# Slot attention with GRU updates, rotary self-attention and routed expert layer

A Trainium2 kernel in raw Bass, and a series of changes to it. Each change is traced through the code, then its result is given.

The kernel runs three slot-attention iterations over 64 context tiles, handled as 16 groups of a four-slot ring, then one rotary causal attention layer and a six-expert feed-forward layer. Matrix operands in the iterations are split into fp16 high and low parts; weight units pass through a seven-slot ring `wr` and a DRAM scratch, and context tiles pass through `cx`, `pn` and `pt`. The scalar engine squares, exponentiates and makes most high parts, the vector engine makes low parts, maxima and normalised weights, gpsimd raises row scales to a power and sums attention, the tensor engine multiplies, and the sync engine moves data. Every engine has its own instruction stream, and explicit semaphores with running counts order them, also between instructions of one engine. After the iterations the same buffers are reused; `rotate`, `head_norm` and `head_scale`, for example, work on planes of `rope_t`.

## The inputs

The reference program's inputs, by name, type and shape:

~~~text
x: float32 [1, 512, 512]
ctx_1024: float32 [1, 8192, 512]
L0_xattn_Wq: float32 [512, 512]
L0_xattn_Wk: float32 [512, 512]
L0_xattn_Wv: float32 [512, 512]
L0_xattn_gru_wi: float32 [1536, 512]
L0_xattn_gru_wh: float32 [1536, 512]
L0_xattn_gru_bi: float32 [1536]
L0_xattn_gru_bh: float32 [1536]
L0_xattn_slot_norm_w: float32 [512]
L0_xattn_input_norm_w: float32 [512]
L0_attn_w_qkv: float32 [1536, 512]
L0_attn_w_out: float32 [512, 512]
L0_attn_q_norm_w: float32 [32]
L0_attn_k_norm_w: float32 [32]
L0_ffn_proj_w: float32 [6, 512]
L0_ffn_anchors: float32 [6, 6]
L0_ffn_routing_temp: float32 []
L0_ffn_w1: float32 [6, 512, 256]
L0_ffn_w2: float32 [6, 256, 512]
~~~

## The kernel

This version passes the check below. Parts that the changes do not touch are left out, as marked.

~~~python
from contextlib import ExitStack
import numpy as np
import concourse.bass as bass
from concourse import mybir
F32 = mybir.dt.float32
F16 = mybir.dt.float16
BF16 = mybir.dt.bfloat16
ALU = mybir.AluOpType
ACT = mybir.ActivationFunctionType
AX = mybir.AxisListType
P = 128
D = 512
C = D // P
K = 512
TT = K // P
M = 8192
NT = M // P
NG = 16
RING = NT // NG
ITERS = 3
H = 16
HD = D // H
HG = H // 4
NE = 6
DE = 256
TOPK = 2
EPS = 1e-6
LN_EPS = 1e-5
QUANT_TEMP = 0.3
SCALE = float(D) ** -0.5
ATT_SCALE = float(HD) ** -0.5
S_X = 2.0 ** 10
S_A = 2.0 ** 15
S_W = 2.0 ** 15
TINY = 1e-30
QK_UNITS = C
GATE_UNITS = 6 * C
UNITS = QK_UNITS + GATE_UNITS
WRING = 7
assert UNITS % WRING == 0 and NT % RING == 0 and NG >= 3
BI, BH, WSLOT, WIN = 0, 12, 24, 28
QW, KW, TEMP, ANCH = 32, 33, 34, 35
LOWER = ANCH + 36
COS = LOWER + 36
SIN = COS + TT * HD
IDENT = SIN + TT * HD
SMALL = IDENT + P
PARTS3 = ((0, 0), (0, 1), (1, 0))
def slot_kernel(nc, x, ctx, wq, wk, wv, wi_t, wh_u, win_b, small, half, wqkv_t, wout_t, w1_t, w2,
                proj_t, out):
    stack = ExitStack()
    with stack:
        def sb(name, shape, dt=F32):
            return stack.enter_context(nc.sbuf_tensor(name, shape, dt))
        def sem(name):
            return stack.enter_context(nc.semaphore(name))
        pt_dram = nc.dram_tensor("pt_scratch", (NT, P, 2 * C * P), F16, kind="Internal").ap()
        wu_dram = nc.dram_tensor("weight_units", (UNITS, P, 2 * C * P), F16, kind="Internal").ap()
        pn = sb("pn", [P, NT * 2 * D], F16)
        pt = sb("pt", [P, RING, 2, C, P], F16)
        cx = sb("cx", [P, RING, D])
        wr = sb("wr", [P, WRING, 2, C, P], F16)
        h32 = sb("h32", [P, C, K])
        hs = sb("hs", [P, 2, C, K], F16)
        qu = sb("qu", [P, 2, C, K], F16)
        ea = sb("ea", [P, 4, K])
        ah = sb("ah", [P, 2, 2, K], F16)
        acc = sb("acc", [P, K])
        diag = sb("diag", [P, TT, P])
# ... lines 70 to 79 left out
        def pn_tile(t, part):
            return pn[:, bass.ds(t * (2 * D) + part * D, D)]
        def pn_w(t, part, c):
            return pn[:, bass.ds(t * (2 * D) + part * D + c * P, P)]
        pn32 = pn[:, :].bitcast(F32)
        def region(at, n):
            return pn32[:, at:at + n]
        base = NT * D
        GU = C * P
        pick = ea[:, 2:4].rearrange("p a k -> p (a k)")[0:NE, 0:NE * P].rearrange("p (e k) -> p e k", e=NE)
        def take(n):
            nonlocal base
            base -= n
            return region(base, n)
        w_all = take(GATE_UNITS * GU).rearrange("p (a g c e) -> p a g c e", a=C, g=6, c=C)
        wiT = take(C * 3 * D).rearrange("p (c e) -> p c e", c=C)
        wv_s = take(C * D).rearrange("p (c e) -> p c e", c=C)
# ... lines 97 to 100 left out
        x_s = take(TT * D).rearrange("p (t d) -> p t d", t=TT)
        assert base >= 4 * D
        wqkv_s = region(0, C * 3 * D).rearrange("p (c e) -> p c e", c=C)
        hw_s = region(0, 12 * K).rearrange("p (q t) -> p q t", q=12)
# ... lines 105 to 107 left out
        TAIL_W = C * 4 * D + 12 * GU + 12 * D
        TAIL_TILES = TAIL_W // D
        vals = [region(TAIL_W + i * TT * D, TT * D).rearrange("p (t d) -> p t d", t=TT) for i in range(6)]
        x1, xn, xnT, q_n, k_n, v_n = vals
        assert TAIL_W + 6 * TT * D <= NT * D
        qT = cx[:, :, :]
        kT = pt[:, :, :, :, :].bitcast(F32).rearrange("p a b c d -> p a (b c d)")
# ... lines 115 to 117 left out
        ps = [stack.enter_context(nc.psum_tensor(f"bank{i}", [P, 512], F32)) for i in range(8)]
        U = ps[0:4]
        SC = ps[4:6]
        TP = ps[6:8]
        RED, BC = ps[7], ps[7]
# ... lines 123 to 133 left out
        g_mm, g_kept = sem("g_mm"), sem("g_kept")
        gate_sq = sem("gate_sq")
        norm_sum = sem("norm_sum")
        norm_in = sem("norm_in")
        gate_sq_sum = sem("gate_sq_sum")
        scales_set = sem("scales_set")
        unit_high, unit_low = sem("unit_high"), sem("unit_low")
        unit_stored = [sem(f"unit_stored{i}") for i in range(WRING)]
        unit_in = [sem(f"unit_in{i}") for i in range(WRING)]
        unit_used = sem("unit_used")
        setup_done = sem("setup_done")
# ... lines 145 to 170 left out
        qkv_mm, qkv_kept = sem("qkv_mm"), sem("qkv_kept")
        rope_sq, head_ms, head_r, qk_set = sem("rope_sq"), sem("head_ms"), sem("head_r"), sem("qk_set")
        qk_turned, qk_kept = sem("qk_turned"), sem("qk_kept")
        s_mm, s_max, s_exp, p_set, p_turned, p_kept, pv_mm, att_kept = (
# ... lines 175 to 180 left out
        NS = len(steps)
        LEAD = 3
        LEAD_T = 3
        LEAD_S = RING
# ... lines 185 to 189 left out
        gb = sb("gb", [P, 3 * C])
        qk_rot = sem("qk_rot")
        def TPB(j):
            return j % 2
        def GB(a):
            return ps[4:8] if a % 2 == 0 else ps[0:4]
        def keep_pT(act, n):
            w = (steps[n][2] + 1) * P
            act.wait_ge(p_turned, n + 1)
            if n >= 4:
                act.wait_ge(pv_mm, n - 3)
            act.activation(pT[:, n % 4].rearrange("p b k -> p (b k)")[:, 0:w], ps[4 + n % 2][:, 0:w], ACT.Copy)\
                .then_inc(p_kept, 1)
        block = stack.enter_context(nc.Block())
        def iterations(eng, body):
            body(0, True)
            with eng.Fori(1, ITERS) as it:
                body(it, False)
        def tiles(eng, body, first=0, last=NG):
            with eng.Fori(first, last) as g:
                for j in range(RING):
                    body(g, j)
        def ahead(g, j, k):
            return g + (j + k) // RING, (j + k) % RING
        def is_first(g):
            return isinstance(g, int) and g == 0
        @block.sync
        def _(sp):
# ... lines 218 to 229 left out
            def load_ctx(g, j):
                sp.dma_start(cx[:, j, :], ctx_v[:, bass.ds((g * RING + j) * D, D)]).then_inc(ctx_in[j], 16)
            for j in range(RING):
                load_ctx(0, j)
            for u in range(UNITS):
                sp.wait_ge(unit_high, u + 1)
                sp.wait_ge(unit_low, u + 1)
                sp.dma_start(wu_dram[u], wr[:, u % WRING].rearrange("p a c e -> p (a c e)"))\
                    .then_inc(unit_stored[u % WRING], 16)
            def load_units(it, first, last):
                for u in range(first, last):
                    if is_first(it) and u < WRING:
                        for s in unit_stored:
                            sp.wait_ge(s, 16 * (UNITS // WRING))
                    else:
                        sp.wait_ge(unit_used, it * UNITS + (u - WRING + 1))
                    sp.dma_start(wr[:, u % WRING].rearrange("p a c e -> p (a c e)"), wu_dram[u])\
                        .then_inc(unit_in[u % WRING], 16)
            load_units(0, 0, QK_UNITS)
            def store_tile(g, j):
                sp.wait_ge(kept, g * RING + j + 1)
                sp.dma_start(pt_dram[bass.ds(g * RING + j, 1)].rearrange("a p n -> p (a n)"),
                             pt[:, j].rearrange("p a c e -> p (a c e)")).then_inc(stored[j], 16)
            def store_and_load(g, j):
                sp.wait_ge(part_low, g * RING + j + 1)
                load_ctx(g + 1, j)
                store_tile(g, j)
            tiles(sp, store_and_load, 0, NG - 1)
            for j in range(RING):
                store_tile(NG - 1, j)
            for s in stored:
                sp.wait_ge(s, 16 * (NG))
            load_units(0, QK_UNITS, UNITS)
            def load_pt(it, g, j):
                sp.wait_ge(scored, it * NT + (g * RING + (j + 1 - RING)))
                sp.dma_start(pt[:, j].rearrange("p a c e -> p (a c e)"),
                             pt_dram[bass.ds(g * RING + j, 1)].rearrange("a p n -> p (a n)")).then_inc(pt_in[j], 16)
            with sp.Fori(1, ITERS) as it:
                load_units(it, 0, QK_UNITS)
                tiles(sp, lambda g, j: load_pt(it, g, j))
                load_units(it, QK_UNITS, UNITS)
            for i in range(TT):
                sp.wait_ge(y_set, i + 1)
                sp.dma_start(out[0, i * P:(i + 1) * P, :], x1[:, i]).then_inc(out_stored, 16)
            sp.wait_ge(out_stored, 16 * TT)
        @block.gpsimd
        def _(pool):
            pool.memset(ones[:, :], 1.0).then_inc(ones_set, 1)
            pool.memset(st[:, 0:1], -0.5).then_inc(ones_set, 1)
            pool.memset(st[:, 1:2], EPS / S_X ** 2).then_inc(ones_set, 1)
            pool.wait_ge(ones_set, 3)
            def power(src, dst, n, done):
                pool.tensor_tensor(dst, src, st[:, 0:1].to_broadcast([P, n]), ALU.pow).then_inc(done, 1)
            pool.wait_ge(ln_stats, 1)
            power(st[:, 8:12], st[:, 12:16], 4, pool_pow)
            pool.wait_ge(norm_in, 1)
            power(st[:, 16:17], st[:, 18:19], 1, pool_pow)
            pool.wait_ge(norm_in, 2)
            power(st[:, 17:18], st[:, 19:20], 1, pool_pow)
            def iteration(it, first):
                pool.wait_ge(sum_in, it + 1)
                power(st[:, 32:36], st[:, 36:40], 4, factor)
                pool.memset(acc[:, :], 0.0).then_inc(acc_done, 1)
                def row_scale(g, j):
                    pool.wait_ge(row_sq, g * RING + j + 1)
                    pool.tensor_tensor(st[:, 44 + j:45 + j], st[:, 40 + j:41 + j], st[:, 1:2], ALU.add).then_inc(row_ms, 1)
                    pool.wait_ge(row_ms, g * RING + j + 1)
                    power(st[:, 44 + j:45 + j], st[:, 48 + j:49 + j], 1, row_r)
                def add(g, j):
                    T = it * NT + g * RING + j
                    pool.wait_ge(attn_set, T + 1)
                    pool.wait_ge(acc_done, T + it + 2)
                    pool.tensor_tensor(acc[:, :], acc[:, :], ea[:, 2 + j % 2], ALU.add).then_inc(acc_done, 1)
                def with_scale(g, j):
                    row_scale(*ahead(g, j, LEAD_S))
                    add(g, j)
                if first:
                    for j in range(LEAD_S):
                        row_scale(0, j)
                    tiles(pool, with_scale, 0, NG - 1)
                    for j in range(RING):
                        add(NG - 1, j)
                else:
                    tiles(pool, add)
            pool.sem_inc(acc_done, 1)
            pool.memset(maskb, 0.0).then_inc(mask_set, 1)
            pool.wait_ge(mask_set, 1)
            pool.affine_select(out=maskb, in_=maskb, compare_op=ALU.is_ge, fill=-1e30, base=0,
                               pattern=[[-1, P]], channel_multiplier=1).then_inc(mask_set, 1)
            iterations(pool, iteration)
            pool.wait_ge(updated, ITERS * NT)
            pool.dma_start(x1, x[0].rearrange("(t p) d -> p t d", p=P)).then_inc(x1_in, 16)
            pool.dma_start(wqkv_s, wqkv_t.rearrange("(c p) e -> p c e", p=P)).then_inc(wqkv_in, 16)
            pool.dma_start(wout_s, wout_t.rearrange("(c p) e -> p c e", p=P)).then_inc(wout_in, 16)
            pool.dma_start(w1_s, w1_t.rearrange("(c p) e -> p c e", p=P)).then_inc(w1_in, 16)
            pool.dma_start(w2_s, w2.rearrange("(q p) e -> p q e", p=P)).then_inc(w2_in, 16)
            for n in range(2):
                pool.wait_ge(ln_stats, 2 + n)
                power(st[:, 8:12], st[:, 12:16], 4, pool_pow)
                if n == 0:
                    for i in range(2 * TT):
                        pool.wait_ge(head_ms, i + 1)
                        power(rope_t[:, 5, (i % 2) * 64:(i % 2) * 64 + H], rope_t[:, 5, (i % 2) * 64 + 16:(i % 2) * 64 + 16 + H],
                              H, head_r)
        @block.scalar
        def _(act):
            def split_high(dst, src, scale, done):
                act.activation(dst, src, ACT.Copy, scale=scale).then_inc(done, 1)
            act.wait_ge(consts_in, 48)
            act.wait_ge(wqk_kept, C)
            act.activation(ea[:, :, :], wqk, ACT.Square, accum_out=st[:, 20:21]).then_inc(wqk_sq, 1)
# ... lines 341 to 343 left out
                act.wait_ge(slots_copied, c + 1)
                split_high(hs[:, 0, c], h32[:, c], S_X, slots_high)
            for n in range(3 * C):
                c, gt = n // 3, n % 3
                act.wait_ge(g_mm, n + 1)
                act.activation(w_all[:, :, 3 + gt, c, :], ps[4 + n % 4][:, :].rearrange("p (a e) -> p a e", a=C),
                               ACT.Copy, scale=sm[:, WIN + c:WIN + c + 1]).then_inc(g_kept, 1)
                if n == 5:
                    act.wait_ge(scales_set, 1)
                    for u in range(QK_UNITS):
                        split_high(wr[:, u, 0], wqk[:, :, u * P:(u + 1) * P], st[:, 24:25], unit_high)
            act.wait_ge(wh_in, 16 * C)
            act.wait_ge(g_kept, 3 * C)
            for u in range(GATE_UNITS):
                if u == 0:
                    act.wait_ge(wqk_sq, 1)
                else:
                    act.wait_ge(gate_sq, u)
                act.activation(ea[:, 0], w_all[:, u // 6, u % 6].rearrange("p c e -> p (c e)"), ACT.Square,
                               accum_out=st[:, 56 + u:57 + u]).then_inc(gate_sq, 1)
            act.wait_ge(scales_set, 2)
            for u in range(QK_UNITS, UNITS):
                g = u - QK_UNITS
                if u >= WRING:
                    act.wait_ge(unit_stored[u % WRING], 16 * (u // WRING))
                split_high(wr[:, u % WRING, 0], w_all[:, g // 6, g % 6], st[:, 26:27], unit_high)
            def iteration(it, first):
                if first:
                    act.wait_ge(slots_copied, C)
                else:
                    act.wait_ge(h_new, C * it)
                act.activation(ea[:, :, :], h32[:, :, :], ACT.Square).then_inc(slot_sq, 1)
                for f in range(C):
                    act.wait_ge(q_kept, C * it + f + 1)
                    split_high(qu[:, 0, f], ea[:, f], 1.0, q_high)
                def square(g, j):
                    act.wait_ge(ctx_in[j], 16 * g + 16)
                    act.activation(junk[:, :], cx[:, j, :], ACT.Square, scale=D ** -0.5 / S_X, accum_out=st[:, 40 + j:41 + j]).then_inc(row_sq, 1)
                def keep(g, j):
                    act.wait_ge(turned, g * RING + j + 1)
                    if not is_first(g):
                        act.wait_ge(stored[j], 16 * g)
                    act.activation(pt[:, j].rearrange("p a c e -> p (a c e)"), TP[j % 2][:, :].bitcast(F16), ACT.Copy)\
                        .then_inc(kept, 1)
                def soft(g, j):
                    act.wait_ge(nmaxed, it * NT + g * RING + j + 1)
                    act.activation(ea[:, j % 2], SC[j % 2][:, :], ACT.Exp, bias=st[:, 80 + j % 2:81 + j % 2],
                                   scale=st[:, 25:26], accum_out=st[:, 84 + j % 2:85 + j % 2]).then_inc(exped, 1)
                def high(g, j):
                    act.wait_ge(attn_set, it * NT + g * RING + j + 1)
                    act.activation(ah[:, j % 2, 0], ea[:, 2 + j % 2], ACT.Copy).then_inc(attn_high, 1)
                def plain(g, j):
                    soft(g, j)
                    high(g, j)
                def full(g, j):
                    soft(g, j)
                    square(*ahead(g, j, LEAD_S))
                    high(g, j)
                    keep(*ahead(g, j, 2))
                if first:
                    for j in range(LEAD_S):
                        if j:
                            act.wait_ge(row_sq, j)
# ... lines 407 to 409 left out
                    for j in range(RING):
                        full(0, j)
                    tiles(act, full, 1, NG - 1)
                    for j in range(RING):
                        soft(NG - 1, j)
                        high(NG - 1, j)
                        if j + 2 < RING:
                            keep(NG - 1, j + 2)
                else:
                    tiles(act, plain)
# ... lines 420 to 422 left out
                for a in range(C):
                    n = C * it + a
                    unit = it * UNITS + QK_UNITS + 6 * a
                    act.wait_ge(unit_used, unit + 4)
                    if a == 0:
# ... lines 428 to 430 left out
                    A = GB(a)
# ... lines 432 to 443 left out
            for i in range(2 * TT):
                act.wait_ge(qk_rot, i + 1)
                act.activation(rope_t[:, 3 + i % 2], rope_t[:, i % 2], ACT.Square).then_inc(rope_sq, 1)
            for n in range(NS):
# ... lines 448 to 466 left out
        def _(dve):
            count = [0]
            def step(ins):
                count[0] += 1
                ins.then_inc(vec, 1)
                dve.wait_ge(vec, count[0])
            def split_low(dst, src, scale, high, done):
                dve.scalar_tensor_tensor(dst, src, scale, high, ALU.mult, ALU.subtract).then_inc(done, 1)
# ... lines 475 to 508 left out
            dve.tensor_copy(st[:, 24:25], st[:, 18:19]).then_inc(scales_set, 1)
            for u in range(QK_UNITS):
                dve.wait_ge(unit_high, u + 1)
                split_low(wr[:, u, 1], wqk[:, :, u * P:(u + 1) * P], st[:, 24:25], wr[:, u, 0], unit_low)
            dve.wait_ge(gate_sq, GATE_UNITS)
            dve.reduce_sum(st[:, 21:22], st[:, 56:56 + GATE_UNITS], AX.X).then_inc(gate_sq_sum, 1)
            dve.wait_ge(norm_sum, 2)
            dve.tensor_scalar(st[:, 17:18], ps[0][:, 8:9], S_W ** -2, TINY, ALU.mult, ALU.add).then_inc(norm_in, 1)
# ... lines 517 to 521 left out
            dve.wait_ge(scales_set, 2)
            for u in range(QK_UNITS, UNITS):
                g = u - QK_UNITS
                dve.wait_ge(unit_high, u + 1)
                split_low(wr[:, u % WRING, 1], w_all[:, g // 6, g % 6], st[:, 26:27], wr[:, u % WRING, 0], unit_low)
            def iteration(it, first):
                def spread(n):
                    for i in range(TT):
                        dve.tensor_scalar(diag[:, i], ident, st[:, 36 + i:37 + i], None, ALU.mult).then_inc(diag_set, 1)
                    dve.wait_ge(bc_mm, 2 * it + n + 1)
                    dve.tensor_copy(rb[:, :], BC[:, :]).then_inc(bc_kept, 1)
                    dve.wait_ge(bc_kept, 2 * it + n + 1)
# ... lines 534 to 542 left out
                def prepare(g, j):
                    t = g * RING + j
                    dve.wait_ge(row_r, t + 1)
                    dve.tensor_scalar(pn_tile(t, 0), cx[:, j], st[:, 48 + j:49 + j], None, ALU.mult).then_inc(part_high, 1)
                    dve.wait_ge(part_high, t + 1)
                    split_low(pn_tile(t, 1), cx[:, j], st[:, 48 + j:49 + j], pn_tile(t, 0), part_low)
                def maximum(g, j):
                    T, b = it * NT + g * RING + j, j % 2
                    dve.wait_ge(scored, T + 1)
                    dve.reduce_max(st[:, 88 + b:89 + b], SC[b][:, :], AX.X).then_inc(maxed, 1)
                    dve.wait_ge(maxed, T + 1)
                    dve.tensor_scalar(st[:, 80 + b:81 + b], st[:, 88 + b:89 + b], st[:, 28:29], None, ALU.mult)\
                        .then_inc(nmaxed, 1)
                def weights(g, j):
                    T, b = it * NT + g * RING + j, j % 2
                    dve.wait_ge(exped, T + 1)
                    dve.reciprocal(st[:, 90 + b:91 + b], st[:, 84 + b:85 + b]).then_inc(recip, 1)
                    dve.wait_ge(recip, T + 1)
                    dve.wait_ge(acc_done, T + it + 1)
                    dve.tensor_scalar(ea[:, 2 + b], ea[:, b], st[:, 90 + b:91 + b], S_A, ALU.mult, ALU.mult)\
                        .then_inc(attn_set, 1)
                    dve.wait_ge(attn_high, T + 1)
                    dve.tensor_tensor(ah[:, b, 1], ea[:, 2 + b], ah[:, b, 0], ALU.subtract).then_inc(attn_low, 1)
                def plain(g, j):
                    maximum(g, j)
                    weights(g, j)
                def full(g, j):
                    maximum(g, j)
                    prepare(*ahead(g, j, LEAD_T))
                    weights(g, j)
                if first:
                    for j in range(LEAD_T):
                        prepare(0, j)
                    tiles(dve, full, 0, NG - 1)
                    for j in range(RING):
                        maximum(NG - 1, j)
                        if j + LEAD_T < RING:
                            prepare(NG - 1, j + LEAD_T)
                        weights(NG - 1, j)
                else:
                    tiles(dve, plain)
# ... lines 584 to 593 left out
                for a in range(C):
                    n = C * it + a
                    A = GB(a)
                    unit = it * UNITS + QK_UNITS + 6 * a
                    dve.wait_ge(unit_used, unit + 3)
                    dve.wait_ge(tanh_r, n + 1)
# ... lines 600 to 605 left out
                    dve.wait_ge(tanh_n, n + 1)
                    dve.wait_ge(tanh_z, n + 1)
                    dve.tensor_tensor(ea[:, 2], h32[:, a], ea[:, 3], ALU.subtract).then_inc(z_step, 1)
                    dve.wait_ge(z_step, 2 * n + 1)
                    dve.scalar_tensor_tensor(ea[:, 2], ea[:, 1], 1.0, ea[:, 2], ALU.add, ALU.mult).then_inc(z_step, 1)
                    dve.wait_ge(z_step, 2 * n + 2)
                    dve.scalar_tensor_tensor(h32[:, a], ea[:, 2], 0.5, ea[:, 3], ALU.mult, ALU.add).then_inc(h_new, 1)
                for c in range(C):
                    dve.wait_ge(slots_high, C * (it + 1) + c + 1)
                    split_low(hs[:, 1, c], h32[:, c], S_X, hs[:, 0, c], slots_low)
            iterations(dve, iteration)
            dve.wait_ge(x1_in, 16)
            for i in range(TT):
                dve.wait_ge(back_turned, i + 1)
                dve.tensor_tensor(x1[:, i], x1[:, i], ps[i][:, :], ALU.add).then_inc(x1_set, 1)
            dve.wait_ge(x1_set, TT)
            layer_norm(x1, xn, 4, xn_set)
            for c in range(C):
                dve.wait_ge(xn_turned, c + 1)
                dve.tensor_copy(xnT[:, c], ps[4 + c][:, :]).then_inc(xnT_set, 1)
            def rotate(n):
                i, w = n // 2, n % 2
                src = ps[(3 * i + w) % 8][:, :]
                cos = sm[:, COS + i * HD:COS + (i + 1) * HD].unsqueeze(1).to_broadcast([P, H, HD])
                sn = sm[:, SIN + i * HD:SIN + (i + 1) * HD].rearrange("p (s d) -> p s d", s=2)
                sh = src.rearrange("p (h s d) -> p h s d", h=H, s=2)
                sw = rope_t[:, 2].rearrange("p (h s d) -> p h s d", h=H, s=2)
                rot = rope_t[:, n % 2]
                dve.wait_ge(qkv_mm, 3 * i + w + 1)
                if n >= 2:
                    dve.wait_ge(qk_set, n - 1)
                dve.tensor_tensor(rot.rearrange("p (h d) -> p h d", h=H), src.rearrange("p (h d) -> p h d", h=H),
                                  cos, ALU.mult).then_inc(rope_step, 1)
                if n >= 1:
                    dve.wait_ge(qk_rot, n)
                for s in range(2):
                    dve.tensor_tensor(sw[:, :, s], sh[:, :, 1 - s], sn[:, s].unsqueeze(1).to_broadcast([P, H, HD // 2]),
                                      ALU.mult).then_inc(rope_step, 1)
                dve.wait_ge(rope_step, 3 * n + 3)
                dve.tensor_tensor(rot, rot, rope_t[:, 2], ALU.add).then_inc(qk_rot, 1)
                if w == 1:
                    dve.wait_ge(qkv_mm, 3 * i + 3)
                    dve.tensor_copy(v_n[:, i], ps[(3 * i + 2) % 8][:, :]).then_inc(qkv_kept, 1)
            def head_norm(n):
                dst, o = (q_n, k_n)[n % 2][:, n // 2], (n % 2) * 64
                ms, r = rope_t[:, 5, o:o + H], rope_t[:, 5, o + 16:o + 16 + H]
                dve.wait_ge(rope_sq, n + 1)
                dve.reduce_sum(ms, rope_t[:, 3 + n % 2].rearrange("p (h d) -> p h d", h=H), AX.X).then_inc(head_sum, 1)
                dve.wait_ge(head_sum, n + 1)
                dve.tensor_scalar(ms, ms, 1 / HD, EPS, ALU.mult, ALU.add).then_inc(head_ms, 1)
            def head_scale(n):
                dst, o = (q_n, k_n)[n % 2][:, n // 2], (n % 2) * 64
                r = rope_t[:, 5, o + 16:o + 16 + H]
                dve.wait_ge(head_r, n + 1)
                dve.tensor_tensor(dst.rearrange("p (h d) -> p h d", h=H), rope_t[:, n % 2].rearrange("p (h d) -> p h d", h=H),
                                  r.unsqueeze(2).to_broadcast([P, H, HD]), ALU.mult).then_inc(qk_set, 1)
            for n in range(2 * TT + 1):
                if n < 2 * TT:
                    if n >= 2:
                        head_scale(n - 2)
                    rotate(n)
                if n >= 1:
                    head_norm(n - 1)
            head_scale(2 * TT - 2)
# ... lines 670 to 677 left out
            def s_maximum(n):
                w = (steps[n][2] + 1) * P
                dve.wait_ge(s_mm, n + 1)
                dve.tensor_reduce(st[:, 56 + n % 4:57 + n % 4], ps[n % 4][:, 0:w], AX.X, ALU.max, negate=True).then_inc(s_max, 1)
            def s_normal(n):
                w = (steps[n][2] + 1) * P
                dve.wait_ge(s_exp, n + 1)
                step(dve.reciprocal(st[:, 72 + n % 2:73 + n % 2], st[:, 60 + n % 4:61 + n % 4]))
                dve.tensor_scalar(ea[:, n % 4, 0:w], ea[:, n % 4, 0:w], st[:, 72 + n % 2:73 + n % 2], None, ALU.mult)\
                    .then_inc(p_set, 1)
            def keep_att(hg):
                dve.wait_ge(pv_mm, 16 * hg + 16)
                dve.tensor_copy(attT[:, hg], ps[6 + hg % 2][:, :]).then_inc(att_kept, 1)
            for n in range(NS + 1):
                if n < NS:
                    s_maximum(n)
                if n >= 1:
                    s_normal(n - 1)
                if n >= 24 and (n - 24) % 16 == 0:
                    keep_att((n - 24) // 16)
            keep_att(HG - 1)
# ... lines 699 to 752 left out
        def _(pe):
            def mm(o, w, r, start=True, stop=True, **kw):
                return pe.matmul(o, w, r, start=start, stop=stop, **kw)
            def turn(o, i):
                return pe.transpose(o, i, ident)
# ... lines 758 to 762 left out
            def gate_product(n):
                c, gt = n // 3, n % 3
                if n >= 4:
                    pe.wait_ge(g_kept, n - 3)
                for k in range(C):
                    ins = mm(ps[4 + n % 4][:, :], wv_s[:, k, c * P:(c + 1) * P], wiT[:, k, gt * D:(gt + 1) * D], k == 0, k == C - 1)
                ins.then_inc(g_mm, 1)
# ... lines 770 to 791 left out
            def iteration(it, first):
                def unit_product(u, bank, move, starts, stops):
                    pe.wait_ge(unit_in[u % WRING], it * (16 * (UNITS // WRING)) + 16 * (u // WRING + 1))
                    for c in range(C):
                        for pi, (a, b) in enumerate(PARTS3):
                            ins = mm(bank[:, :], wr[:, u % WRING, a, c, :], move[:, b, c, :],
                                     starts and c == 0 and pi == 0, stops and c == C - 1 and pi == 2)
                    ins.then_inc(unit_used, 1)
                def slot_sums(col):
                    for i in range(TT):
                        cs = col(i)
                        for m, src in enumerate(cs):
                            ins = mm(RED[:, i:i + 1], src, ones[:, 0:1], m == 0, m == len(cs) - 1)
                    ins.then_inc(sum_mm, 1)
                def broadcast(n):
                    pe.wait_ge(diag_set, TT * (2 * it + n + 1))
                    mm(BC[:, :], ones[:, :], diag[:, :, :].rearrange("p a b -> p (a b)")).then_inc(bc_mm, 1)
# ... lines 809 to 819 left out
                def turn_tile(g, j):
                    t = g * RING + j
                    pe.wait_ge(part_low, t + 1)
                    for a in range(2):
                        for c in range(C):
                            ins = pe.transpose(TP[j % 2][:, :].bitcast(F16)[:, (a * C + c) * P:(a * C + c + 1) * P],
                                               pn_w(t, a, c), ident16)
                    ins.then_inc(turned, 1)
                def scores(g, j):
                    if first:
                        pe.wait_ge(kept, g * RING + j + 1)
                    else:
                        pe.wait_ge(pt_in[j], (it - 1) * (16 * NG) + (16 * g + 16))
                    for c in range(C):
                        for pi, (a, b) in enumerate(PARTS3):
                            ins = mm(SC[j % 2][:, :], pt[:, j, a, c, :], qu[:, b, c, :], c == 0 and pi == 0, c == C - 1 and pi == 2)
                    ins.then_inc(scored, 1)
                def update(g, j, last=False):
                    t = g * RING + j
                    pe.wait_ge(attn_high, it * NT + t + 1)
                    pe.wait_ge(attn_low, it * NT + t + 1)
                    for c in range(C):
                        for pi, (a, b) in enumerate(PARTS3):
                            ins = mm(U[c][:, :], pn_w(t, a, c), ah[:, j % 2, b], False, last and pi == 2, skip_group_check=True)
                    ins.then_inc(updated, 1)
                if first:
# ... lines 846 to 853 left out
                def turn_ahead(g, j):
                    pe.wait_ge(kept, g * RING + j + LEAD_T - 1)
                    turn_tile(*ahead(g, j, LEAD_T))
                def scores_ahead(g, j):
                    pe.wait_ge(exped, it * NT + g * RING + j + 1)
                    scores(*ahead(g, j, 2))
                def full(g, j):
                    update(g, j)
                    if first:
                        turn_ahead(g, j)
                    scores_ahead(g, j)
                tiles(pe, full, 0, NG - 1)
                for j in range(RING):
                    update(NG - 1, j, j == RING - 1)
                    if first and j + LEAD_T < RING:
                        turn_ahead(NG - 1, j)
                    if j + 2 < RING:
                        scores_ahead(NG - 1, j)
                pe.wait_ge(acc_done, it * NT + NT + it + 2)
                slot_sums(lambda i: [acc[:, i * P:(i + 1) * P]])
                for a in range(C):
                    B = GB(a)
                    u0 = QK_UNITS + 6 * a
                    n = C * it + a
                    if a >= 2:
# ... lines 879 to 899 left out
            def turn_xn(n):
                pe.wait_ge(xn_set, TT * (n + 1))
                for c in range(C):
                    for i in range(TT):
                        ins = turn(ps[4 + c][:, i * P:(i + 1) * P], xn[:, i, c * P:(c + 1) * P])
                    ins.then_inc(xn_turned, 1)
                pe.wait_ge(xnT_set, C * (n + 1))
            turn_xn(0)
            pe.wait_ge(wqkv_in, 16)
            for i in range(TT):
                for w in range(3):
                    n = 3 * i + w
                    if n >= 8:
                        m = n - 8
                        pe.wait_ge(qk_set, 2 * (m // 3) + min(m % 3 + 1, 2))
                        if m % 3 == 2:
                            pe.wait_ge(qkv_kept, m // 3 + 1)
                    for c in range(C):
                        ins = mm(ps[n % 8][:, :], xnT[:, c, i * P:(i + 1) * P], wqkv_s[:, c, w * D:(w + 1) * D], c == 0, c == C - 1)
                    ins.then_inc(qkv_mm, 1)
            pe.wait_ge(qk_set, 2 * TT)
            pe.wait_ge(qkv_kept, TT)
            for n in range(2 * HG):
# ... lines 923 to 929 left out
            def s_product(n):
                hg, hh, i = steps[n]
                w = (i + 1) * P
                r = slice(HD * hh, HD * hh + HD)
                if n >= 4:
                    pe.wait_ge(s_exp, n - 3)
                mm(ps[n % 4][:, 0:w], qT[r, hg, i * P:(i + 1) * P], kT[r, hg, 0:w], True, False,
                   tile_position=(HD * hh, 0), skip_group_check=True)
                mm(ps[n % 4][:, i * P:w], identb, maskb, False, True, skip_group_check=True).then_inc(s_mm, 1)
            def turn_p(n):
                i = steps[n][2]
                pe.wait_ge(p_set, n + 1)
                if n >= 2:
                    pe.wait_ge(p_kept, n - 1)
                for b in range(i + 1):
                    ins = turn(ps[4 + n % 2][:, b * P:(b + 1) * P], ea[:, n % 4, b * P:(b + 1) * P])
                ins.then_inc(p_turned, 1)
            def pv(n):
                hg, hh, i = steps[n]
                pe.wait_ge(p_kept, n + 1)
                if hg >= 2 and hh == 0 and i == 0:
                    pe.wait_ge(att_kept, hg - 1)
                for b in range(i + 1):
                    ins = mm(ps[6 + hg % 2][HD * hh:HD * hh + HD, i * P:(i + 1) * P],
                             v_n[:, b, (4 * hg + hh) * HD:(4 * hg + hh + 1) * HD], pT[:, n % 4, b], b == 0, b == i,
                             tile_position=(0, HD * hh), skip_group_check=True)
                ins.then_inc(pv_mm, 1)
# ... lines 957 to 978 left out
            def hidden(q):
                if q >= 2:
                    pe.wait_ge(h_act, q - 1)
                for c in range(C):
                    ins = mm(ps[4 + q % 2][:, :], w1_s[:, c, q * P:(q + 1) * P], xnT[:, c, :], c == 0, c == C - 1)
                ins.then_inc(h_mm, 1)
            def weight_rows(e):
                if e >= 2:
                    pe.wait_ge(hw_set, 2 * (e - 1))
                mm(ps[6 + e % 2][:, :], pick[:, e], rb[0:NE, :]).then_inc(wb_mm, 1)
            def expert_out(q):
                pe.wait_ge(hw_set, q + 1)
                for i in range(TT):
                    ins = mm(ps[i][:, :], hw_s[:, q, i * P:(i + 1) * P], w2_s[:, q, :], q == 0, q == 11)
                    if q == 11:
                        ins.then_inc(y_mm, 1)
            hidden(0)
            hidden(1)
            pe.wait_ge(w_set, 1)
            for i in range(TT):
                ins = pe.transpose(ps[6][0:NE, i * P:(i + 1) * P], rope_t[:, 2, 64 + i * NE:64 + (i + 1) * NE], ident)
            ins.then_inc(w_turned, 1)
            pe.wait_ge(wT_kept, 1)
            pe.wait_ge(pick_set, 1)
            weight_rows(0)
            weight_rows(1)
            for q in range(12):
                if q + 2 < 12:
                    hidden(q + 2)
                if q % 2 == 1 and q // 2 + 2 < NE:
                    weight_rows(q // 2 + 2)
                expert_out(q)
_INS = ['x', 'ctx', 'wq', 'wk', 'wv', 'wi_t', 'wh_u', 'win_b', 'small', 'half', 'wqkv_t', 'wout_t', 'w1_t', 'w2', 'proj_t']
def layouts(x, ctx_1024, L0_xattn_Wq, L0_xattn_Wk, L0_xattn_Wv, L0_xattn_gru_wi, L0_xattn_gru_wh,
            L0_xattn_gru_bi, L0_xattn_gru_bh, L0_xattn_slot_norm_w, L0_xattn_input_norm_w, L0_attn_w_qkv,
            L0_attn_w_out, L0_attn_q_norm_w, L0_attn_k_norm_w, L0_ffn_proj_w, L0_ffn_anchors,
            L0_ffn_routing_temp, L0_ffn_w1, L0_ffn_w2):
    f = lambda a: np.asarray(a)
    cols = lambda a, n: f(a).reshape(n, P).T
    rows = lambda a: np.broadcast_to(f(a).reshape(1, -1), (P, f(a).size))
    half = HD // 2
    inv = (1.0 / np.float32(10000.0) ** (np.arange(half, dtype=np.float32) * np.float32(2.0) / np.float32(HD))).astype(np.float32)
    ang = np.arange(K, dtype=np.float32)[:, None] * inv[None, :]
    cos, sin = np.cos(ang), np.sin(ang)
    by_tile = lambda a: a.reshape(TT, P, HD).transpose(1, 0, 2).reshape(P, TT * HD)
    cos = by_tile(np.concatenate([cos, cos], axis=1).astype(np.float32))
    sin = by_tile(np.concatenate([-sin, sin], axis=1).astype(np.float32))
    lower = rows(np.tril(np.ones((NE, NE), np.float32), -1))
    small = np.concatenate([
        cols(L0_xattn_gru_bi, 12), cols(L0_xattn_gru_bh, 12), cols(L0_xattn_slot_norm_w, C), cols(L0_xattn_input_norm_w, C),
        np.tile(f(L0_attn_q_norm_w), 4)[:, None], np.tile(f(L0_attn_k_norm_w), 4)[:, None], rows(L0_ffn_routing_temp),
        rows(L0_ffn_anchors), lower, cos, sin, np.eye(P, dtype=np.float32)], axis=1)
    wh_u = f(L0_xattn_gru_wh).reshape(3, C, P, C, P).transpose(4, 1, 0, 3, 2)
    return {
        "x": f(x), "ctx": f(ctx_1024), "wq": f(L0_xattn_Wq), "wk": f(L0_xattn_Wk), "wv": f(L0_xattn_Wv),
        "wi_t": f(L0_xattn_gru_wi).T, "wh_u": wh_u, "win_b": rows(L0_xattn_input_norm_w), "small": small,
        "half": np.concatenate([np.eye(P), np.zeros((P, P))], axis=1).astype(np.float16),
        "wqkv_t": f(L0_attn_w_qkv).T, "wout_t": f(L0_attn_w_out).T,
        "w1_t": f(L0_ffn_w1).transpose(1, 0, 2).reshape(D, NE * DE), "w2": f(L0_ffn_w2).reshape(NE * DE, D),
        "proj_t": f(L0_ffn_proj_w).reshape(NE, C, P).transpose(2, 1, 0).reshape(P, C * NE),
    }
def kernel(**inputs):
    import concourse.bacc as _bacc
    from concourse.bass_utils import run_bass_kernel_spmd as _run
    nc = _bacc.Bacc("TRN2", target_bir_lowering=False, num_devices=1)
    arrays, args = {}, []
    laid = layouts(**inputs)
    for name in _INS:
        a = np.ascontiguousarray(laid[name])
        arrays[f"in_{name}"] = a
        args.append(nc.dram_tensor(f"in_{name}", a.shape, mybir.dt.from_np(a.dtype), kind="ExternalInput").ap())
    args.append(nc.dram_tensor("out_0", (1, K, D), F32, kind="ExternalOutput").ap())
    slot_kernel(nc, *args)
    r = _run(nc, [arrays], core_ids=[0])
    return r.results[0]["out_0"]
~~~

## The check

Each version is built for the chip and then run in the instruction-level simulator with its race detector on. The run must end, and the outputs must be finite and agree with the reference within bounds. A version can fail by a data race (a PSUM bank conflict among them), a semaphore race, a deadlock, NaN or inf, wrong values, a read of memory that it has not written, or a refusal by the build. The simulator fills memory that was never written with NaN and refuses most reads of bytes that still belong to an earlier tile.

## Change 1, to the kernel above

~~~diff
--- before.py
+++ after.py
@@ -301,13 +301,15 @@
                     pool.wait_ge(acc_done, T + it + 2)
                     pool.tensor_tensor(acc[:, :], acc[:, :], ea[:, 2 + j % 2], ALU.add).then_inc(acc_done, 1)
                 def with_scale(g, j):
-                    row_scale(*ahead(g, j, LEAD_S))
+                    row_scale(*ahead(g, j, LEAD_T))
                     add(g, j)
                 if first:
-                    for j in range(LEAD_S):
+                    for j in range(LEAD_T):
                         row_scale(0, j)
                     tiles(pool, with_scale, 0, NG - 1)
                     for j in range(RING):
+                        if j + LEAD_T < RING:
+                            row_scale(NG - 1, j + LEAD_T)
                         add(NG - 1, j)
                 else:
                     tiles(pool, add)
~~~

The change makes gpsimd's `row_scale` run `LEAD_T` tiles ahead of `add` instead of `LEAD_S`, and issues the remaining tile's `row_scale` inside the last group's loop. Two things are to be checked: whether each of the `NT` tiles gets `row_scale` exactly once and in order, and whether no cycle of waits joins `row_scale`, `prepare`, `weights` and `add` through `row_r` and `attn_set`.

`LEAD_T` is 3 and `RING` is 4. The prologue issues `row_scale` for tiles 0, 1 and 2. `tiles(pool, with_scale, 0, NG - 1)` covers 15 groups, and `ahead(g, j, LEAD_T)` issues tiles 3 to 62. In the last group `j + LEAD_T < RING` holds only for `j` = 0, which issues tile 63. That is 3 + 60 + 1 = 64 calls in ascending order, as the counts t+1 on `row_sq` and `row_ms` require.

On gpsimd `row_scale` of tile t+3 stands between `add` of t-1 and `add` of t. That earlier `add` needs `attn_set` at t, from `weights` of t-1, which the vector engine issues before `prepare` of t+3. `prepare` of t+3 waits for `row_r` at t+4 and precedes `weights` of t.

`weights` of t waits for `acc_done` at t+1: for t above 0, the initial increment, the memset and the t-1 adds through tile t-2. At the end, `prepare` of 63 precedes `weights` of 60, and `row_scale` of 63 precedes `add` of 60. For t above 0, `row_sq` at t+4 comes from `square` of t+3, which the scalar engine issues right after `soft` of t-1. The load behind it waits for `part_low` at t, from `prepare` of t-1, so `row_scale` of t-1 has left the `st` slot that both tiles use. Every wait points to earlier work, so no circle closes.

Verdict: it passes the check.

Result: the version passed the check.

## Change 2, to the kernel above

~~~diff
--- before.py
+++ after.py
@@ -632,12 +632,8 @@
                 sw = rope_t[:, 2].rearrange("p (h s d) -> p h s d", h=H, s=2)
                 rot = rope_t[:, n % 2]
                 dve.wait_ge(qkv_mm, 3 * i + w + 1)
-                if n >= 2:
-                    dve.wait_ge(qk_set, n - 1)
                 dve.tensor_tensor(rot.rearrange("p (h d) -> p h d", h=H), src.rearrange("p (h d) -> p h d", h=H),
                                   cos, ALU.mult).then_inc(rope_step, 1)
-                if n >= 1:
-                    dve.wait_ge(qk_rot, n)
                 for s in range(2):
                     dve.tensor_tensor(sw[:, :, s], sh[:, :, 1 - s], sn[:, s].unsqueeze(1).to_broadcast([P, H, HD // 2]),
                                       ALU.mult).then_inc(rope_step, 1)
~~~

The change removes from `rotate` the wait on `qk_set` before the cosine product and the wait on `qk_rot` before the two sine products. Two things are to be checked: whether `rope_t[:, n % 2]` is overwritten only after `head_scale(n - 2)` has finished reading it, and whether `rope_t[:, 2]` is overwritten only after the previous `rotate`'s final add has finished reading it.

`head_scale(0)` reads `rope_t[:, 0]` and raises `qk_set`. At `n` = 2 the loop issues it just before `rotate(2)`, whose cosine product writes `rope_t[:, 0]`. Between them only `dve.wait_ge(qkv_mm, 3 * i + w + 1)` remains, a count of 4. The tensor engine reaches that count without waiting for `qk_set`, because its wait starts at product 8. That overwrite is unordered, but a second fault comes earlier in the stream.

`rotate(0)` ends with the add that reads `rope_t[:, 2]` and raises `qk_rot`. `rotate(1)` then waits for `qkv_mm` at 2, writes its cosine product to `rope_t[:, 1]`, and at `s` = 0 writes `sw[:, :, 0]`, half of `rope_t[:, 2]`. The last `rope_step` wait, at 3, stood before the add, so nothing on the vector engine waits for the add's completion before this product. The first sine product of `rotate(1)` races with that read, at `n` = 1.

The Trainium skill's VectorE page reports that one intervening Vector operation removes the stale reads it measured. The cosine product intervenes here too, but this hazard is a write after a read, which that page does not measure. What is shown is a break of the check's ordering rule; whether a chip would be harmed is not shown.

Verdict: it fails with a data race.

Result: the version failed with a data race.

~~~text
RaceCondition: Single-core race (core 0)
WRITE(wr) without proper synchronization with prior op READ(wr) which is DVE instruction #1362, but this WRITE is only synchronized with DVE instructions through #1361.
Prior Instruction I-2360 : DVE TensorTensor wait:S[rope_step]>=3 out=[dt.float32@wr_set:[[3584, 128], [1, 512]]] in=[dt.float32@wr_set:[[3584, 128], [1, 512]], dt.float32@wr_set+1024:[[3584, 128], [1, 512]]] op=AluOpType.add  update:S[qk_rot]++1
Current Instruction I-2363 : DVE TensorTensor out=[dt.float32@wr_set+1024:[[3584, 128], [32, 16], [1, 16]]] in=[dt.float32@bank1_set+16:[[512, 128], [32, 16], [1, 16]], dt.float32@sm_set+235:[[491, 128], [0, 16], [1, 16]]] op=AluOpType.mult  update:S[rope_step]++1
~~~

## Change 3, to the kernel above

~~~diff
--- before.py
+++ after.py
@@ -370,6 +370,7 @@
             def iteration(it, first):
                 if first:
                     act.wait_ge(slots_copied, C)
+                    act.wait_ge(gate_sq, 4 * C)
                 else:
                     act.wait_ge(h_new, C * it)
                 act.activation(ea[:, :, :], h32[:, :, :], ACT.Square).then_inc(slot_sq, 1)
~~~

The change adds, in the scalar engine's first `iteration`, a wait for `gate_sq` to reach `4 * C` before the Square of `h32` into `ea`. Two things are to be checked: whether increments that do not depend on this wait bring `gate_sq` to `4 * C`, and whether that Square's write of `ea` is ordered after all `GATE_UNITS` earlier writes of `ea[:, 0]`.

Each of the `GATE_UNITS` = 24 Squares in the scalar loop `for u in range(GATE_UNITS)` raises `gate_sq` by one, and `4 * C` is 16. That loop is issued before `iteration` is defined, so all 24 stand ahead of the new wait. The first waits for `wqk_sq`, raised by an earlier scalar Square; Square u waits for `gate_sq` at u, raised by Square u-1. No increment lies behind the new wait, and 24 covers 16.

A count of 16 speaks only for Squares 0 to 15; the other eight are ordered elsewhere. The vector engine passes `dve.wait_ge(gate_sq, GATE_UNITS)` before `split_low` of units 4 and up. Units 0 to 3 bring `unit_low` to 4, so 5 means unit 4's low half. The sync engine waits for 5 before the DMA that raises `unit_stored[4]`.

At `u` = 11 the scalar engine waits for `unit_stored[4]` at 16, since 11 % 7 is 4 and 11 // 7 is 1. That wait precedes `iteration`, so all 24 writes of `ea[:, 0]` are complete before the Square of `h32` starts, and the new wait is already met on arrival.

Verdict: it passes the check.

Result: the version passed the check.
